# A change to a kernel

A Trainium2 kernel in raw Bass. Each change is traced through the code before it is run; then its result is given, and at the end why.

## The inputs

From the reference program:

~~~python
kernel_name = 'mk_adaln_d1_jaxref_r4_e992a8'
~~~

The reference program's inputs, by name, type and shape:

~~~text
L0_attn_x: float32 [2, 2048, 256]
L0_attn_Wq: float32 [256, 256]
L0_attn_bq: float32 [256]
L0_attn_Wk: float32 [256, 256]
L0_attn_bk: float32 [256]
L0_attn_Wv: float32 [256, 256]
L0_attn_bv: float32 [256]
L0_attn_Wo: float32 [256, 256]
L0_attn_bo: float32 [256]
L0_ffn_norm_gamma: float32 [256]
L0_ffn_slot_norm_gamma: float32 [256]
L0_ffn_slot_embeds: float32 [8, 128, 256]
L0_ffn_w1: float32 [8, 256, 1024]
L0_ffn_b1: float32 [8, 1024]
L0_ffn_w2: float32 [8, 1024, 256]
L0_ffn_b2: float32 [8, 256]
L0_c: float32 [2, 256]
L0_wmod: float32 [256, 1536]
~~~

## The kernel

This version passes the check below. Parts that the changes do not touch are left out, as marked.

~~~python
from contextlib import ExitStack
import concourse.bass as bass
from concourse import mybir
F32 = mybir.dt.float32
BF16 = mybir.dt.bfloat16
FP16 = mybir.dt.float16
I32 = mybir.dt.int32
U32 = mybir.dt.uint32
ALU = mybir.AluOpType
ACT = mybir.ActivationFunctionType
AX = mybir.AxisListType
P = 128
LN_EPS = 1e-5
GATE_MIN = 0.25
NORM_MIN = 1e-12
class Count:
    def __init__(self, base=0):
        self.base, self.n = base, 0
    def next(self):
        self.n += 1
        return self.base + self.n
class Area:
    def __init__(self, whole, start=0):
        self.whole, self.at = whole, start
# ... lines 25 to 37 left out
def row0(ap, i):
    names = "xyz"[:len(ap.shape) - 2]
    inner = " ".join(names)
    return ap[bass.ds(i, 1)].rearrange(f"o p {inner} -> (o p) {inner}")
def row(ap, i):
    names = "xyz"[:len(ap.shape) - 2]
    inner = " ".join(names)
    return ap[:, bass.ds(i, 1)].rearrange(f"p o {inner} -> p (o {names[0]}) {' '.join(names[1:])}")
def adaln_block(nc, x, Wq, bq, Wk, bk, Wv, bv, Wo, bo, gamma, slot_gamma, slot_embeds,
                w1, b1, w2, b2, c, wmod, out):
    B, L, D = x.shape
    E, S, _ = slot_embeds.shape
    HID = w1.shape[2]
    H = 16
    DH = D // H
    U = int(0.6 * 512)
    M = E * S
    NT = L // P
    DC = D // P
    HC = HID // P
    SCALE = 1.0 / DH ** 0.5
    RMS = D ** 0.5
    HALF = L // 2
    G = 4
    GW = G * P
    NG = NT // G
# ... lines 64 to 66 left out
    PAIRS = H // 2
# ... lines 68 to 76 left out
    opens = lambda u: u == 0 or UNITS[u - 1][0] < UNITS[u][0]
    LAST_FIRST_HALF = max(u for u in range(NU) if UNITS[u][2] == 0)
# ... lines 79 to 84 stand in the diff
    k_parts = [nc.dram_tensor(f"k_parts{b}", [3, D, KW], BF16).ap() for b in range(B)]
    heads_out = [nc.dram_tensor(f"heads_out{b}", [L * H, DH], F32).ap() for b in range(B)]
    mod_dram = nc.dram_tensor("mod_rows", [B, 6 * D], F32).ap()
    with ExitStack() as ctx:
        def sb(name, shape, dt=F32):
            return ctx.enter_context(nc.sbuf_tensor(name, shape, dt))
        def sem(name):
            return ctx.enter_context(nc.semaphore(name))
        PS = ctx.enter_context(nc.psum_tensor("psum", [P, 8, 512], F32))
        X = sb("x_res", [P, B, NT, D])
        Wqs, Wks, Wvs, Wos = (sb(n, [P, DC, D]) for n in ("Wq_sb", "Wk_sb", "Wv_sb", "Wo_sb"))
        WoG = sb("Wo_gated", [P, DC, D])
        boG = sb("bo_gated", [P, D])
        bqc, bkc = sb("bq_col", [P, DC]), sb("bk_col", [P, DC])
        bqB, bvB, boB = (sb(n, [P, D]) for n in ("bq_row", "bv_row", "bo_row"))
        gamB = sb("gamma_row", [P, D])
        modC = sb("mod_cols", [P, 2, DC, B])
        modR = sb("mod_rows_sb", [P, B, 4, D])
        SNT = sb("slots_T", [P, DC, M])
        b1s = sb("b1_cols", [P, E, HC])
        identF = sb("identF", [P, P])
# ... lines 106 to 113 left out
        stat6 = sb("stat6", [P, NT, 6])
        mv = sb("mean_var", [P, NT, 2])
        rs_v, rs_y, rs_a = sb("rs_v", [P, NT]), sb("rs_y", [P, NT]), sb("rs_a", [P, NT])
        rstd = sb("rstd", [P, NT])
        rms = sb("rms", [P, NT])
        ss = sb("sumsq", [P, NT])
# ... lines 120 to 124 left out
        XN = XN1[:, :, 0:D]
# ... lines 126 to 197 left out
        W1 = a.take([DC, HID])
        W2 = a.take([HC, D])
        B2 = a.take([D])
# ... lines 201 to 203 left out
        CM = a.take([M])
        AO = a.take([4, D])
        AT = a.take([2, D])
        sq = a.take([D])
# ... lines 208 to 213 left out
        Y = a.take([2, D])
# ... lines 215 to 218 left out
        nrm, z2, rz2 = (sb(n, [P, NT]) for n in ("nrm", "z2", "rz2"))
# ... lines 220 to 223 left out
        vstep, pstep = sem("vector_step"), sem("pool_step")
        consts_ready, sil_ready, mod_ready, mod_done = sem("consts_ready"), sem("sil_ready"), sem("mod_ready"), sem("mod_done")
        sn_ready, snT_ready, snT_done, setup_done = sem("sn_ready"), sem("snT_ready"), sem("snT_done"), sem("setup_done")
        var_ready, sqrt_done = sem("var_ready"), sem("sqrt_done")
# ... lines 228 to 236 left out
        wog_ready, ln1_ready = sem("wo_gated_ready"), sem("ln1_ready")
# ... lines 238 to 248 left out
        os_ready, oT_ready, oT_used, on_ready = sem("os_ready"), sem("oT_ready"), sem("oT_used"), sem("on_ready")
        pads_ready = sem("pads_ready")
# ... lines 251 to 256 stand in the diff
        w1_in, w2_in = sem("w1_in"), sem("w2_in")
        cmax_done, cmT_ready, diag_ready, mxb_ready, mxr_ready = (
# ... lines 259 to 262 left out
        e2_ready, e2x_ready, e2T_ready, y_ready, y_done = sem("e2_ready"), sem("e2x_ready"), sem("e2T_ready"), sem("y_ready"), sem("y_done")
# ... lines 264 to 268 left out
        heads_rows = [h.rearrange("(t p h) d -> t p (h d)", p=P, h=H) for h in heads_out]
        @block.sync
        def _(sp):
# ... lines 272 to 312 left out
            def head_to_sbuf(b, i, par):
                h0 = i * (2 * DH) + par * DH
                sp.wait_ge(base_ready, b * (H * NT) + i * 32 + (par + 1) * NT)
                at = 0
# ... lines 317 to 319 left out
                at = 0
# ... lines 321 to 334 left out
            def queries_to_sbuf(b, g):
                col = (g // 2) * GW + (g % 2) * HALF
                if g == 3:
                    sp.wait_ge(qnT_ready, b * NT + G)
                for cc in range(DC):
                    sp.dma_start(QG[:, g % 3, cc], q_parts[b][:, cc * P:(cc + 1) * P, col:col + GW].rearrange("r p n -> p r n")).then_inc(qg_in[g % 3], 16)
            def attention_keys(b):
                sp.wait_ge(pads_ready, 3 * (b + 1))
                with sp.Fori(0, PAIRS) as i:
                    for par in range(2):
                        h0 = i * (2 * DH) + par * DH
                        sp.wait_ge(k2_used, b * H + i * 2 + (par + 1))
                        at = 0
# ... lines 348 to 360 stand in the diff
                    sp.wait_ge(scattered[k], B * PAIRS * CH * 16)
# ... lines 362 to 374 stand in the diff
                        sp.wait_ge(y_done, b * NT + i * 2 + (par + 3))
                        sp.dma_start(row0(out_v[b], i * 2 + par), Y[:, par]).then_inc(y_out[par], 16)
# ... lines 377 to 380 left out
            for g in range(3):
                queries_to_sbuf(0, g)
            for u in range(NU):
                parts_to_dram(1, u)
                if u == share(G + 1)[-1]:
                    queries_to_sbuf(0, 3)
# ... lines 387 to 401 stand in the diff
                sp.wait_ge(y_out[par], B * (NT // 2) * 16)
            sp.wait_ge(zero_out, 64)
        @block.gpsimd
        def _(pool):
            g = nc.gpsimd
            ps = Count()
# ... lines 408 to 416 left out
            pool.wait_ge(pstep, ps.next())
# ... lines 418 to 427 left out
            def hdiff(b, i):
# ... lines 429 to 431 left out
                for cc in range(DC):
                    g.tensor_tensor(HD[:, cc].rearrange("p (a n) -> p a n", a=2), hT(2 * i + 1, cc), hT(2 * i, cc), ALU.subtract).then_inc(hd_ready, 1)
            def third_part(b, u):
                pool.wait_ge(part2_ready, b * NU + u + 1)
                g.tensor_tensor(SPL[:, u % SLOTS, 2], R1[:, u % 3], SPL[:, u % SLOTS, 1], ALU.subtract).then_inc(parts_ready, 1)
                if u % 10 == 0:
                    hdiff(b, u // 10)
            def normalised(b, k):
                pool.wait_ge(xT_ready, b * 8 + (k - 1) * 2)
                for j in range(G):
                    t = (k // 2) * G + (k % 2) * (NT // 2) + j
                    last = g.tensor_scalar(XH[:, k % 2, j], X[:, b, t], mv[:, t, 0:1], rstd[:, t:t + 1], ALU.subtract, ALU.mult)
                last.then_inc(xhat_ready, 1)
            def value_bias(b, t):
# ... lines 446 to 451 stand in the diff
                NMv = NM[:].rearrange("p t h r -> p (t h) r")
                g.tensor_copy(NMv[:, :, 0], nm).then_inc(pstep, 1)
                pool.wait_ge(pstep, ps.next())
                g.tensor_tensor(nmr, nm, NMv[:, :, 0], ALU.subtract).then_inc(pstep, 1)
                pool.wait_ge(pstep, ps.next())
                g.tensor_copy(NMv[:, :, 1], nmr).then_inc(pstep, 1)
                pool.wait_ge(pstep, ps.next())
                g.tensor_tensor(NMv[:, :, 2], nmr, NMv[:, :, 1], ALU.subtract).then_inc(nm_ready, 1)
# ... lines 460 to 525 left out
                    normalised(1, 3)
# ... lines 527 to 532 stand in the diff
            pads(1)
# ... lines 534 to 537 left out
        def _(act):
# ... lines 539 to 544 left out
            last.then_inc(ss_ready, 1)
            act.wait_ge(var_ready, 1)
            s.activation(rs_y[:], rs_v[:], ACT.Sqrt).then_inc(sqrt_done, 1)
# ... lines 548 to 584 left out
            def attend(b):
                def take_queries(i, par, n):
                    act.wait_ge(gathered, b * H + i * 2 + (n + 3))
                    s.activation(QS[0:TERMS + 5, par, 0:U], PS[0:TERMS + 5, 4, 0:U], ACT.Identity).then_inc(qs_ready, 1)
                def exps(i, par, gs):
                    for k in gs:
# ... lines 591 to 593 left out
                        slot = k % 4
                        s.activation(PX[:, slot, :, 0:U], PS[:, 2 * (k % 2):2 * (k % 2) + 2, 0:U], ACT.Exp, scale=SCALE).then_inc(p_ready, 1)
                take_queries(0, 0, 0)
                def act_head(i, par, more):
                    exps(i, par, range(0, 7))
                    if more:
                        take_queries(i, 1 - par, par + 1)
# ... lines 601 to 620 stand in the diff
                def turned(i, par, n):
                    act.wait_ge(xsT_ready, b * NT + i * 2 + (n + 1))
                    s.activation(XT[:, par], PS[:, par, 0:D].rearrange("p (c n) -> p c n", c=DC), ACT.Identity).then_inc(xt_ready, 1)
                def keep_logits(i, par):
                    act.wait_ge(lg_ready, b * NT + i * 2 + (par + 1))
                    s.activation(row(LS, i * 2 + par), PS[:, 2 + 2 * par:4 + 2 * par].rearrange("p a n -> p (a n)"), ACT.Identity).then_inc(lg_copied, 1)
# ... lines 627 to 634 left out
                for k in range(2):
                    act.wait_ge(mxb_ready, 2 * b + k + 1)
                    s.activation(MXR[:, k * 512:(k + 1) * 512], PS[:, 6 + k], ACT.Identity).then_inc(mxr_ready, 1)
# ... lines 638 to 641 left out
                    s.activation(E1[:, NT // 2:NT], E1[:, NT // 2:NT], ACT.Exp).then_inc(e1_ready, 1)
# ... lines 643 to 652 stand in the diff
                    s.activation(E2[:, par], LS[:, t] if isinstance(t, int) else row(LS, t), ACT.Exp, bias=nrm[:, bass.ds(t, 1)],
                                 accum_out=z2[:, bass.ds(t, 1)]).then_inc(e2_ready, 1)
                def combine_turned(i, par):
                    act.wait_ge(e2x_ready, b * NT + i * 2 + (par + 1))
                    act.wait_ge(y_ready, b * NT + i * 2 + (par + 1))
# ... lines 658 to 669 stand in the diff
            act.wait_ge(mod_in, 16 * 6)
# ... lines 671 to 684 left out
            maxima(1)
# ... lines 686 to 695 stand in the diff
            v = nc.vector
            vs = Count()
            def refine(n, out_, mult):
                a_, y_, v_ = rs_a[:, 0:n], rs_y[:, 0:n], rs_v[:, 0:n]
                v.reciprocal(a_, y_).then_inc(vstep, 1)
                dve.wait_ge(vstep, vs.next())
                v.tensor_tensor(a_, a_, v_, ALU.mult).then_inc(vstep, 1)
                dve.wait_ge(vstep, vs.next())
                v.tensor_tensor(a_, a_, y_, ALU.add).then_inc(vstep, 1)
                dve.wait_ge(vstep, vs.next())
                v.reciprocal(a_, a_).then_inc(vstep, 1)
                dve.wait_ge(vstep, vs.next())
                v.tensor_scalar(out_, a_, 2.0 * mult, None, ALU.mult).then_inc(vstep, 1)
                dve.wait_ge(vstep, vs.next())
            dve.wait_ge(sil_ready, 1)
            v.tensor_scalar(ce, ce, 1.0, None, ALU.add).then_inc(vstep, 1)
# ... lines 712 to 819 left out
            def maxima(b):
                def row_maximum(i, par, t):
# ... lines 822 to 825 left out
                    v.tensor_tensor_reduce(SC[:, t % 4], PS[:, 4 + 2 * (t % 2):6 + 2 * (t % 2)].rearrange("p a n -> p (a n)"), SC[:, t % 4], 1.0, -3.0e38,
                                           ALU.add, ALU.max, SMX[:, i * 2 + par, t:t + 1]).then_inc(max_done, 1)
# ... lines 828 to 833 stand in the diff
                v.tensor_scalar(negmax[:].rearrange("p t h -> p h t"), SMX, -1.0, None, ALU.mult)
                v.tensor_tensor(spars[:].rearrange("p t h -> p h t"), SMX, SMN, ALU.subtract).then_inc(vstep, 1)
                dve.wait_ge(vstep, vs.next())
# ... lines 837 to 844 left out
                dve.wait_ge(vstep, vs.next())
                spTf = spT.rearrange("p k n -> p (k n)")
                for q in range(ROUNDS):
                    for k in range(3):
                        last = v.tensor_scalar(cmpo[:, k], spTf, cand.bitcast(F32)[:, k:k + 1], 0.0, ALU.is_ge, ALU.add, accum_out=cnt[:, k:k + 1])
# ... lines 850 to 855 stand in the diff
                    v.tensor_reduce(picked, pick, AX.X, ALU.max).then_inc(vstep, 1)
                    v.tensor_scalar(steps, steps, 2, None, ALU.logical_shift_right).then_inc(vstep, 1)
                    vs.next()
                    dve.wait_ge(vstep, vs.next())
                    v.tensor_tensor(found, found, picked, ALU.bitwise_xor).then_inc(vstep, 1)
                    dve.wait_ge(vstep, vs.next())
                    v.tensor_tensor(cand, steps, found.to_broadcast([P, 3]), ALU.bitwise_xor).then_inc(vstep, 1)
                    dve.wait_ge(vstep, vs.next())
                thr = found.bitcast(F32)[:, 0:1]
                v.tensor_scalar(masks[:, 0], spT, thr, None, ALU.is_gt)
                v.tensor_scalar(masks[:, 1], spT, thr, None, ALU.is_equal).then_inc(masks_ready, 1)
# ... lines 867 to 872 stand in the diff
                v.tensor_copy(totS, PS[:, 7, H:2 * H]).then_inc(vstep, 1)
                dve.wait_ge(vstep, vs.next())
                th = lambda ap: ap.rearrange("p (t h) -> p t h", h=H)
                v.tensor_tensor(th(rA), th(PS[:, 6, NT * H:2 * NT * H]), totS.rearrange("p (o h) -> p o h", o=1).to_broadcast([P, NT, H]), ALU.add)
                v.tensor_tensor(rB, PS[:, 6, 0:NT * H], MK[:, 0], ALU.mult).then_inc(vstep, 1)
                dve.wait_ge(vstep, vs.next())
                v.tensor_tensor(rA, rA, MK[:, 1], ALU.mult).then_inc(vstep, 1)
                dve.wait_ge(vstep, vs.next())
                v.tensor_tensor(rA, rA, rB, ALU.add).then_inc(vstep, 1)
                dve.wait_ge(vstep, vs.next())
                v.tensor_tensor(rB, MK[:, 0], MK[:, 1], ALU.add).then_inc(vstep, 1)
                dve.wait_ge(vstep, vs.next())
                v.tensor_scalar(rB, rB, -float(2 * L), float(2 * L), ALU.mult, ALU.add).then_inc(vstep, 1)
                dve.wait_ge(vstep, vs.next())
                v.tensor_tensor(rank[:].rearrange("p t h -> p (t h)"), rA, rB, ALU.add).then_inc(rank_ready, 1)
                dve.wait_ge(rank_ready, b + 1)
            def attend(b):
# ... lines 890 to 896 left out
                def build(i, par, n):
# ... lines 898 to 902 left out
                    v.tensor_copy(SK[:, par, :, TERMS:TERMS + 3], NM[:, :, bass.ds(h, 1)].rearrange("p t o r -> p t (o r)")).then_inc(sk_ready, 1)
                def indices(i, par, n):
                    dve.wait_ge(idx_ready, b * H + i * 2 + (n + 1))
                    dve.wait_ge(scattered[par], b * (PAIRS * CH * 16) + (i * (CH * 16) + (n // 2) * CH * 16))
                    v.tensor_scalar(IDX[:, par], PS[:, 7, CH * P:CH * P + CH], hcol[:, bass.ds(i * 2 + n, 1)], None, ALU.add).then_inc(idx_used, 1)
# ... lines 908 to 910 left out
                def finish(i, par, n):
                    dve.wait_ge(oT_ready, b * H + i * 2 + (n + 1))
# ... lines 913 to 919 stand in the diff
                        build(i, par, par + 2)
                        onehot(i, par, par + 2)
                    if not first:
                        finish(i, 1 - par, par - 1)
                    indices(i, par, par)
                    take_out(i, par)
# ... lines 926 to 930 left out
                for par in range(2):
# ... lines 932 to 985 stand in the diff
                    t = i * 2 + n
                    v.scalar_tensor_tensor(out=XS[:, par], in0=XN[:, t] if isinstance(t, int) else row(XN, t), scalar=rms[:, bass.ds(t, 1)], in1=gamB[:],
                                           op0=ALU.mult, op1=ALU.mult).then_inc(xs_ready, 1)
                def maxima(i, par):
                    t = i * 2 + par
                    tile = LS[:, t] if isinstance(t, int) else row(LS, t)
                    dve.wait_ge(lg_copied, b * NT + i * 2 + (par + 3))
                    dve.wait_ge(cmax_done, b * (NT + 1) + i * 2 + (par + 1))
                    v.tensor_tensor(CM, CM, tile, ALU.max).then_inc(cmax_done, 1)
# ... lines 995 to 1031 left out
                def hidden(e):
                    dve.wait_ge(h_ready, b * E + e + 1)
                    dve.wait_ge(eo_ready, b * E + e)
                    v.tensor_tensor(HBs, PS[:, 2:4].rearrange("p a (j n) -> p (a j) n", n=P),
                                    b1s[:, bass.ds(e, 1)].rearrange("p o j -> p (o j)").rearrange("p (j o) -> p j o", o=1).to_broadcast([P, HC, P]),
                                    ALU.add).then_inc(hb_ready, 1)
# ... lines 1038 to 1045 left out
                n0 = vs.base + vs.n
                dve.wait_ge(mxr_ready, 2 * b + 1)
                dve.wait_ge(zero_out, 64)
# ... lines 1049 to 1070 stand in the diff
                    if UNITS[u][0] < NG - 1:
                        normalised(UNITS[u][0] + 1)
# ... lines 1073 to 1078 left out
            v.memset(rs_a[:], 0.0).then_inc(ln1_ready, 2)
            maxima(0)
            select(0)
# ... lines 1082 to 1091 stand in the diff
            mm, tr = nc.tensor.matmul, nc.tensor.transpose
            pe.sem_inc(k2_used, 2)
            pe.sem_inc(gathered, 2)
            pe.sem_inc(p_used, 2)
            pe.sem_inc(aoT_ready, 4)
# ... lines 1097 to 1100 left out
            pe.sem_inc(at_ready, 2)
            pe.sem_inc(x1_done, 2)
            pe.sem_inc(lg_copied, 2)
            pe.sem_inc(y_ready, 2)
            pe.sem_inc(y_done, 2)
# ... lines 1106 to 1168 left out
            def maxima(b):
# ... lines 1170 to 1198 left out
                with pe.Fori(0, PAIRS - 1) as i:
                    for par in range(2):
# ... lines 1201 to 1206 stand in the diff
                for k in range(2):
                    last = tr(PS[:, 6, k * P:(k + 1) * P], spf[:, k * P:(k + 1) * P], identF[:])
# ... lines 1209 to 1211 left out
                for q in range(ROUNDS):
                    pe.wait_ge(cnt_ready, b * ROUNDS + q + 1)
                    mm(PS[:, 7, 0:3], same_head[:], cnt[:, 0:3], start=True, stop=True).then_inc(tot_ready, 1)
                    natural(b, q)
                    if b == 0:
                        for u in share(q):
# ... lines 1218 to 1224 stand in the diff
                last.then_inc(mkT_ready, 1)
                pe.wait_ge(mk_ready, b + 1)
                for k in range(1, NT):
                    w = (NT - k) * H
                    mm(PS[:, 6].rearrange("p (g n) -> p g n", g=2)[:, :, k * H:NT * H], onesB[:], MK[:, :, 0:w], start=(k == 1), stop=False, skip_group_check=True)
                mm(PS[:, 6], below[:], MK.rearrange("p g n -> p (g n)"), start=False, stop=True, skip_group_check=True)
# ... lines 1231 to 1234 left out
            def attend(b):
# ... lines 1236 to 1303 left out
                pe_head(PAIRS - 1, 0, False, 1)
                pe_head(PAIRS - 1, 1, False, 0)
                turn(PAIRS - 1, 1)
# ... lines 1307 to 1331 stand in the diff
                    for cc in range(DC):
                        last = tr(PS[:, par, cc * P:(cc + 1) * P], XS[:, par, cc * P:(cc + 1) * P], identF[:])
# ... lines 1334 to 1372 left out
                def hidden(e):
# ... lines 1374 to 1378 left out
                    pe.wait_ge(w1_in, b * (E * 16) + e * 16 + 16)
                    pe.wait_ge(hb_ready, b * E + e)
                    pe.wait_ge(slt_ready, b * E + e + 1)
                    for j in range(HC):
                        for cc in range(DC):
                            last = mm(PS[:, 2 + j // 4, (j % 4) * P:(j % 4 + 1) * P], W1[:, cc, j * P:(j + 1) * P], SLT[:, cc], start=(cc == 0), stop=(cc == DC - 1))
                    last.then_inc(h_ready, 1)
# ... lines 1386 to 1396 stand in the diff
                    for e in range(E):
                        last = tr(PS[:, 2 * par + e // 4, (e % 4) * P:(e % 4 + 1) * P], E2[:, par, e * P:(e + 1) * P], identF[:])
                    last.then_inc(e2x_ready, 1)
                def mix(i, par):
                    pe.wait_ge(e2T_ready, b * NT + i * 2 + (par + 1))
                    pe.wait_ge(y_done, b * NT + i * 2 + (par + 1))
                    for e in range(E):
                        last = mm(PS[:, 4 + par, 0:D], E2T[:, par, e], EO[:, e], start=(e == 0), stop=(e == E - 1))
                    last.then_inc(y_ready, 1)
# ... lines 1406 to 1426 left out
            pe.wait_ge(resid_ready, B * NU)
            pe.wait_ge(kbarp_ready, B)
            pe.wait_ge(qn_ready, NT)
            attend(0)
            maxima(1)
# ... lines 1432 to 1442 stand in the diff
        'L0_ffn_w1', 'L0_ffn_b1', 'L0_ffn_w2', 'L0_ffn_b2', 'L0_c', 'L0_wmod']
_OUTS = [((2, 2048, 256), 'float32')]
# ... lines 1445 to 1461 left out
~~~

## The check

Each version is built for the chip and then run in the instruction-level simulator with its race detector on. The run must end, and the outputs must be finite and agree with the reference within bounds. A version can fail by a data race, a semaphore race, a deadlock, NaN or inf, wrong values, a read of memory that it has not written, or a refusal by the build. The simulator fills memory that was never written with NaN and refuses most reads of bytes that still belong to an earlier tile.

## Change 1, to the kernel above

~~~diff
--- before.py
+++ after.py
@@ -79,6 +79,7 @@
     K2 = K1 + HALF
     KW = K2 + HALF
     share = lambda q: range(q * NU // ROUNDS, (q + 1) * NU // ROUNDS)
+    tiles_of_head = lambda h: () if h < 2 else (h - 2,) if h < H - 2 else (NT - 4 + 2 * (h % 2), NT - 3 + 2 * (h % 2))
     token_tile = lambda t: (t // G // 2) * G + (t // G % 2) * (NT // 2) + t % G
     assert (B, L, D, S, HID, NT * H) == (2, 2048, 256, P, 1024, 256) and UP % 2 == 0
     q_parts = [nc.dram_tensor(f"q_parts{b}", [3, D, L], BF16).ap() for b in range(B)]
@@ -251,6 +252,7 @@
         scattered = [sem(f"scattered{i}") for i in range(2)]
         ao_in = [sem(f"ao_in{i}") for i in range(4)]
         aoT_ready, at_ready, wo_ready, x1_done = sem("aoT_ready"), sem("at_ready"), sem("wo_ready"), sem("x1_done")
+        boG_ready, x_biased = sem("bo_gated_ready"), sem("x_biased")
         xh2_ready, h2_ready, ss_ready = sem("xh2_ready"), sem("h2_ready"), sem("ss_ready")
         xs_ready, xsT_ready, xt_ready, lg_ready, xn_ready = sem("xs_ready"), sem("xsT_ready"), sem("xt_ready"), sem("lg_ready"), sem("xn_ready")
         lg_copied = sem("lg_copied")
@@ -348,13 +350,15 @@
                         for n in (3, 2, 1):
                             sp.dma_start(K2S[par][at:at + n * DH, :], k_parts[b][0:n, bass.ds(h0, DH), K1:KW]).then_inc(k2_in[par], 16)
                             at += n * DH
-            def heads_to_sbuf(b, n0, n1):
+            def head_rows(b, t):
+                n = (4, 2)[b]
+                sp.wait_ge(aoT_ready, b * NT + t + 5 - n)
+                sp.dma_start(AO[:, t % n], heads_rows[b][t]).then_inc(ao_in[t % n], 16)
+            def first_rows(b):
                 for k in range(2):
                     sp.wait_ge(scattered[k], (b + 1) * PAIRS * CH * 16)
-                with sp.Fori(n0, n1) as i:
-                    for j in range(4):
-                        sp.wait_ge(aoT_ready, b * NT + i * 4 + (j + 1))
-                        sp.dma_start(AO[:, j], row0(heads_rows[b], i * 4 + j)).then_inc(ao_in[j], 16)
+                for t in range((4, 2)[b]):
+                    head_rows(b, t)
             def weights(b):
                 sp.wait_ge(oT_used, B * H)
                 for k in range(2):
@@ -362,13 +366,16 @@
                 if b:
                     for par in range(2):
                         sp.wait_ge(y_out[par], b * (NT // 2) * 16)
-                with sp.Fori(0, E) as e:
+                for e in range(E):
                     sp.wait_ge(h_ready, b * E + e)
-                    sp.dma_start(W1, row0(w1.rearrange("e (c p) n -> e p c n", p=P), e)).then_inc(w1_in, 16)
+                    sp.dma_start(W1, w1[e].rearrange("(c p) n -> p c n", p=P)).then_inc(w1_in, 16)
                     sp.wait_ge(eo_ready, b * E + e)
-                    sp.dma_start(W2, row0(w2.rearrange("e (j p) n -> e p j n", p=P), e)).then_inc(w2_in, 16)
+                    sp.dma_start(W2, w2[e].rearrange("(j p) n -> p j n", p=P)).then_inc(w2_in, 16)
+                    if b == 0 and e < E - 1:
+                        for par in range(2):
+                            head_rows(1, 2 * e + 2 + par)
                     sp.wait_ge(eo_done, b * E + e)
-                    sp.dma_start(B2, b2[bass.ds(e, 1), :].to_broadcast([P, D])).then_inc(w2_in, 16)
+                    sp.dma_start(B2, b2[e:e + 1, :].to_broadcast([P, D])).then_inc(w2_in, 16)
             def results(b):
                 with sp.Fori(0, NT // 2) as i:
                     for par in range(2):
@@ -387,15 +394,17 @@
             attention_keys(0)
             first_heads(1)
             other_heads(1)
-            for g in range(NG):
+            for g in range(3):
                 queries_to_sbuf(1, g)
             sp.wait_ge(base_ready, 2 * NT + B * H * NT)
-            heads_to_sbuf(0, 0, NT // 4)
+            first_rows(0)
+            queries_to_sbuf(1, 3)
+            for t in range(4, NT):
+                head_rows(0, t)
             attention_keys(1)
-            heads_to_sbuf(1, 0, 1)
+            first_rows(1)
             weights(0)
             results(0)
-            heads_to_sbuf(1, 1, NT // 4)
             weights(1)
             results(1)
             for par in range(2):
@@ -446,6 +455,11 @@
                 tt = token_tile(t)
                 pool.wait_ge(v_copied, b * NT + t + 1)
                 g.tensor_tensor(V[:, tt, :, 0:DH], V[:, tt, :, 0:DH], bvB[:].rearrange("p (h d) -> p h d", h=H), ALU.add).then_inc(v_done, 1)
+            def output_bias(b):
+                gated = (boB, boG)[b]
+                g.tensor_tensor(gated[:], boB[:], modR[:, b, 0], ALU.mult).then_inc(boG_ready, 1)
+                pool.wait_ge(boG_ready, B - b)
+                g.tensor_tensor(X[:, b], X[:, b], gated[:].rearrange("p (o d) -> p o d", o=1).to_broadcast([P, NT, D]), ALU.add).then_inc(x_biased, 1)
             def shifts(b):
                 pool.wait_ge(sp_ready, b + 1)
                 nm = negmax[:].rearrange("p t h -> p (t h)")
@@ -527,6 +541,8 @@
             pool.wait_ge(qk_ready, B * NU)
             pads(0)
             attend(0)
+            for b in reversed(range(B)):
+                output_bias(b)
             shifts(1)
             for t in range(NT):
                 value_bias(1, t)
@@ -601,20 +617,25 @@
                     exps(i, par, range(7, 8))
                 for h in range(H):
                     act_head(h // 2, h % 2, h < H - 1)
-            def project_heads(b):
-                act.wait_ge(oT_used, H * (b + 1))
-                with act.Fori(0, NT // 2) as i:
-                    for par in range(2):
-                        act.wait_ge(aoT_ready, b * NT + i * 2 + (par + 5))
-                        s.activation(AT[:, par], PS[:, par, 0:D], ACT.Identity).then_inc(at_ready, 1)
-                act.wait_ge(var_ready, 4 + 2 * b)
+                    if b == 1:
+                        if h == 1:
+                            root(4)
+                        for t in tiles_of_head(h - 1):
+                            square(0, t)
+                if b == 1:
+                    for t in tiles_of_head(H - 1):
+                        square(0, t)
+                    root(5)
+            def take_heads(b, t, i=0):
+                act.wait_ge(aoT_ready, b * NT + i * 2 + (t + 5))
+                s.activation(AT[:, t % 2], PS[:, 5 if b else 2 + t % 2, 0:D], ACT.Identity).then_inc(at_ready, 1)
+            def root(n):
+                act.wait_ge(var_ready, n)
                 s.activation(rs_y[:], rs_v[:], ACT.Sqrt).then_inc(sqrt_done, 1)
-                with act.Fori(0, NT) as t:
-                    act.wait_ge(h2_ready, b * NT + t + 1)
-                    act.wait_ge(ss_ready, b * NT + t + 1)
-                    s.activation(sq, row(XN, t), ACT.Square, accum_out=ss[:, bass.ds(t, 1)]).then_inc(ss_ready, 1)
-                act.wait_ge(var_ready, 5 + 2 * b)
-                s.activation(rs_y[:], rs_v[:], ACT.Sqrt).then_inc(sqrt_done, 1)
+            def square(b, t):
+                act.wait_ge(h2_ready, b * NT + t + 1)
+                act.wait_ge(ss_ready, b * NT + t + 1)
+                s.activation(sq, XN[:, t], ACT.Square, accum_out=ss[:, t:t + 1]).then_inc(ss_ready, 1)
             def experts(b):
                 for k in range(2):
                     act.wait_ge(scattered[k], B * PAIRS * CH * 16)
@@ -643,10 +664,16 @@
                 def gelu(e):
                     act.wait_ge(hb_ready, b * E + e + 1)
                     s.activation(HBs, HBs, ACT.Gelu).then_inc(hg_ready, 1)
+                def rows_turned(e):
+                    if b == 0:
+                        for par in range(2):
+                            take_heads(1, par, e)
                 dispatch(0, 0)
                 with act.Fori(0, E - 1) as e:
                     dispatch(e, 1)
+                    rows_turned(e)
                     gelu(e)
+                rows_turned(E - 1)
                 gelu(E - 1)
                 def combine_exp(i, par, n):
                     t = i * 2 + n
@@ -658,12 +685,23 @@
                     s.activation(E2T[:, par].rearrange("p e n -> p (e n)"), PS[:, 2 * par:2 * par + 2].rearrange("p a n -> p (a n)"), ACT.Identity).then_inc(e2T_ready, 1)
                 act.wait_ge(eo_ready, (b + 1) * E)
                 act.wait_ge(eo_done, (b + 1) * E)
+                if b == 0:
+                    root(6)
                 combine_exp(0, 0, 0)
                 combine_exp(0, 1, 1)
-                with act.Fori(0, NT // 2 - 1) as i:
-                    for par in range(2):
-                        combine_turned(i, par)
-                        combine_exp(i, par, par + 2)
+                if b == 0:
+                    for t in range(NT - 2):
+                        combine_turned(t // 2, t % 2)
+                        combine_exp(t // 2, t % 2, t % 2 + 2)
+                        for k in range(2 * t, min(2 * t + 2, NT)):
+                            square(1, k)
+                        if t == NT // 2:
+                            root(7)
+                else:
+                    with act.Fori(0, NT // 2 - 1) as i:
+                        for par in range(2):
+                            combine_turned(i, par)
+                            combine_exp(i, par, par + 2)
                 for par in range(2):
                     combine_turned(NT // 2 - 1, par)
             deviations(0)
@@ -686,10 +724,9 @@
             for q in range(ROUNDS):
                 take_natural(1, q)
                 take_values(1, q)
-            project_heads(0)
+                take_heads(0, q)
             attend(1)
             experts(0)
-            project_heads(1)
             experts(1)
         @block.vector
         def _(dve):
@@ -828,6 +865,40 @@
                 for h in range(H):
                     for t in range(NT):
                         row_maximum(h // 2, h % 2, t)
+            def add_heads(b, t, i=0):
+                xt = X[:, b, t] if isinstance(i, int) else row(X[:, b], i * 2 + t)
+                at = stat6[:, t] if isinstance(i, int) else row(stat6[:], i * 2 + t)
+                if isinstance(i, int) and t == 0:
+                    dve.wait_ge(x_biased, B)
+                dve.wait_ge(wo_ready, b * NT + i * 2 + (t + 1))
+                v.tensor_tensor(xt, xt, PS[:, ((4, 6), (6, 7))[b][t % 2], 0:D], ALU.add).then_inc(x1_done, 1)
+                dve.wait_ge(x1_done, b * NT + i * 2 + (t + 3))
+                v.bn_stats(at, xt)
+            def spread(b):
+                v.memset(rs_a[:], 0.0).then_inc(vstep, 1)
+                dve.wait_ge(vstep, vs.next())
+                for t in range(NT):
+                    last = v.bn_aggr(mv[:, t], stat6[:, t])
+                last.then_inc(vstep, 1)
+                dve.wait_ge(vstep, vs.next())
+                v.tensor_scalar(rs_v[:], mv[:, :, 1], LN_EPS, None, ALU.add).then_inc(var_ready, 1)
+            def spread_roots(b):
+                dve.wait_ge(sqrt_done, 4 + 2 * b)
+                refine(NT, rstd[:], 1.0)
+            def second_norm(b, tiles):
+                for t in tiles:
+                    v.scalar_tensor_tensor(out=XN[:, t], in0=X[:, b, t], scalar=mv[:, t, 0:1], in1=modR[:, b, 2],
+                                           op0=ALU.subtract, op1=ALU.mult).then_inc(xh2_ready, 1)
+                for t in tiles:
+                    dve.wait_ge(xh2_ready, b * NT + t + 1)
+                    v.scalar_tensor_tensor(out=XN[:, t], in0=XN[:, t], scalar=rstd[:, t:t + 1], in1=modR[:, b, 1],
+                                           op0=ALU.mult, op1=ALU.add).then_inc(h2_ready, 1)
+            def row_norms(b):
+                v.memset(CM, -3.0e38).then_inc(cmax_done, 1)
+                dve.wait_ge(ss_ready, 1 + NT * (b + 1))
+                v.tensor_scalar(rs_v[:], ss[:], NORM_MIN * NORM_MIN, None, ALU.max).then_inc(var_ready, 1)
+                dve.wait_ge(sqrt_done, 5 + 2 * b)
+                refine(NT, rms[:], RMS)
             def select(b):
                 dve.wait_ge(relu_done, (b + 1) * (H * 17) + 2)
                 dve.wait_ge(max_done, (b + 1) * (H * NT) + 4)
@@ -850,6 +921,8 @@
                     last.then_inc(cnt_ready, 1)
                     if b == 0 and q:
                         split_units(1, share(q - 1))
+                    if b == 1 and q > 1:
+                        add_heads(0, q - 2)
                     dve.wait_ge(tot_ready, b * ROUNDS + q + 1)
                     v.scalar_tensor_tensor(out=pick, in0=PS[:, 7, 0:3], scalar=U - 0.5, in1=steps, op0=ALU.is_ge, op1=ALU.mult).then_inc(vstep, 1)
                     dve.wait_ge(vstep, vs.next())
@@ -867,6 +940,9 @@
                 if b == 0:
                     split_units(1, share(ROUNDS - 1))
                     second_part(1, NU - 1)
+                else:
+                    for t in range(NT - 2, NT):
+                        add_heads(0, t)
                 dve.wait_ge(mkT_ready, b + 1)
                 v.tensor_copy(MK.rearrange("p g n -> p (g n)"), PS[:, 6].bitcast(BF16)[:, 0:4 * P]).then_inc(mk_ready, 1)
                 dve.wait_ge(prefix_ready, b + 1)
@@ -913,7 +989,7 @@
                     v.tensor_reduce(OR, PS[:, 7, 0:CH * P].rearrange("p (j g d) -> p j d g", g=4, d=32)[:, :, 0:DH + 1], AX.X, ALU.add).then_inc(oT_used, 1)
                     dve.wait_ge(oT_used, b * H + i * 2 + (n + 1))
                     v.reciprocal(ORr, OR[:, :, DH]).then_inc(vstep, 1)
-                    dve.wait_ge(vstep, i * 2 + (vs.base + vs.n + n + 1))
+                    dve.wait_ge(vstep, vs.next() if b else i * 2 + (vs.base + vs.n + n + 1))
                     v.tensor_tensor(ON[:, par], OR[:, :, 0:DH], ORr.rearrange("p (j o) -> p j o", o=1).to_broadcast([P, CH, DH]), ALU.mult).then_inc(on_ready, 1)
                 def dve_head(i, par, first, last):
                     if not last:
@@ -932,54 +1008,26 @@
                     build(0, par, par)
                     onehot(0, par, par)
                 for cc in range(DC):
-                    v.tensor_tensor(WoG[:, cc], Wos[:, cc], modR[:, b, 0], ALU.mult)
-                v.tensor_tensor(boG[:], boB[:], modR[:, b, 0], ALU.mult).then_inc(wog_ready, 1)
-                dve_head(0, 0, True, False)
-                dve_head(0, 1, False, False)
-                with dve.Fori(1, PAIRS - 1) as i:
-                    for par in range(2):
-                        dve_head(i, par, False, False)
-                dve_head(PAIRS - 1, 0, False, True)
-                dve_head(PAIRS - 1, 1, False, True)
-                finish(PAIRS - 1, 1, 1)
-                vs = Count(vs.base + vs.n + H)
-            def project_heads(b):
-                nonlocal vs
-                n0 = vs.base + vs.n
-                with dve.Fori(0, NT // 2) as i:
-                    for par in range(2):
-                        xt = row(X[:, b], i * 2 + par)
-                        v.tensor_tensor(xt, xt, boG[:], ALU.add).then_inc(vstep, 1)
-                        dve.wait_ge(vstep, i * 2 + (n0 + par + 1))
-                        dve.wait_ge(wo_ready, b * NT + i * 2 + (par + 1))
-                        v.tensor_tensor(xt, xt, PS[:, 2 + par, 0:D], ALU.add).then_inc(x1_done, 1)
-                        dve.wait_ge(x1_done, b * NT + i * 2 + (par + 3))
-                        v.bn_stats(row(stat6[:], i * 2 + par), xt)
-                vs = Count(n0 + NT)
-                v.memset(rs_a[:], 0.0).then_inc(vstep, 1)
-                dve.wait_ge(vstep, vs.next())
-                for t in range(NT):
-                    last = v.bn_aggr(mv[:, t], stat6[:, t])
-                last.then_inc(vstep, 1)
-                dve.wait_ge(vstep, vs.next())
-                v.tensor_scalar(rs_v[:], mv[:, :, 1], LN_EPS, None, ALU.add).then_inc(var_ready, 1)
-                dve.wait_ge(sqrt_done, 4 + 2 * b)
-                refine(NT, rstd[:], 1.0)
-                with dve.Fori(0, NT // 2) as i:
-                    for par in range(2):
-                        t = i * 2 + par
-                        v.scalar_tensor_tensor(out=row(XN, t), in0=row(X[:, b], t), scalar=mv[:, bass.ds(t, 1), 0], in1=modR[:, b, 2],
-                                               op0=ALU.subtract, op1=ALU.mult).then_inc(xh2_ready, 1)
-                    for par in range(2):
-                        t = i * 2 + par
-                        dve.wait_ge(xh2_ready, b * NT + i * 2 + (par + 1))
-                        v.scalar_tensor_tensor(out=row(XN, t), in0=row(XN, t), scalar=rstd[:, bass.ds(t, 1)], in1=modR[:, b, 1],
-                                               op0=ALU.mult, op1=ALU.add).then_inc(h2_ready, 1)
-                v.memset(CM, -3.0e38).then_inc(cmax_done, 1)
-                dve.wait_ge(ss_ready, 1 + NT * (b + 1))
-                v.tensor_scalar(rs_v[:], ss[:], NORM_MIN * NORM_MIN, None, ALU.max).then_inc(var_ready, 1)
-                dve.wait_ge(sqrt_done, 5 + 2 * b)
-                refine(NT, rms[:], RMS)
+                    last = v.tensor_tensor(WoG[:, cc], Wos[:, cc], modR[:, b, 0], ALU.mult)
+                last.then_inc(wog_ready, 1)
+                if b == 1:
+                    spread(0)
+                    for h in range(H):
+                        dve_head(h // 2, h % 2, h == 0, h >= H - 2)
+                        if h == 2:
+                            spread_roots(0)
+                        second_norm(0, tiles_of_head(h))
+                    finish(PAIRS - 1, 1, 1)
+                else:
+                    dve_head(0, 0, True, False)
+                    dve_head(0, 1, False, False)
+                    with dve.Fori(1, PAIRS - 1) as i:
+                        for par in range(2):
+                            dve_head(i, par, False, False)
+                    dve_head(PAIRS - 1, 0, False, True)
+                    dve_head(PAIRS - 1, 1, False, True)
+                    finish(PAIRS - 1, 1, 1)
+                    vs = Count(vs.base + vs.n + H)
             def experts(b):
                 nonlocal vs
                 def xn_tile(i, par, n):
@@ -1049,22 +1097,47 @@
                 shift0(0, 0)
                 dve.wait_ge(mxr_ready, 2 * b + 2)
                 dve_expert(0, True, False)
+                if b == 0:
+                    for par in range(2):
+                        add_heads(1, par)
                 with dve.Fori(1, E - 1) as e:
                     dve_expert(e, False, False)
+                    if b == 0:
+                        for par in range(2):
+                            add_heads(1, par, e)
                 dve_expert(E - 1, False, True)
+                if b == 0:
+                    for t in range(NT - 2, NT):
+                        add_heads(1, t)
+                    vs = Count(n0 + 2 * E - 1)
+                    spread(1)
+                    n0 = vs.base + vs.n + 1 - 2 * E
                 expert_out(E - 1, 0)
                 vs = Count(n0 + 2 * E)
-                n0 = vs.base + vs.n
-                with dve.Fori(0, NT // 2) as i:
-                    for par in range(2):
-                        t = i * 2 + par
-                        dve.wait_ge(e2_ready, b * NT + i * 2 + (par + 1))
-                        v.reciprocal(rz2[:, bass.ds(t, 1)], z2[:, bass.ds(t, 1)]).then_inc(vstep, 1)
-                        dve.wait_ge(vstep, i * 2 + (n0 + par + 1))
-                        dve.wait_ge(y_ready, b * NT + i * 2 + (par + 3))
+                if b == 0:
+                    spread_roots(1)
+                def result(i, par, step):
+                    t = i * 2 + par
+                    dve.wait_ge(e2_ready, b * NT + i * 2 + (par + 1))
+                    v.reciprocal(rz2[:, bass.ds(t, 1)], z2[:, bass.ds(t, 1)]).then_inc(vstep, 1)
+                    dve.wait_ge(vstep, step)
+                    dve.wait_ge(y_ready, b * NT + i * 2 + (par + 3))
+                    if b or not isinstance(i, int) or i:
                         dve.wait_ge(y_out[par], b * (NT // 2 * 16) + i * 16)
-                        v.scalar_tensor_tensor(out=Y[:, par], in0=PS[:, 4 + par, 0:D], scalar=rz2[:, bass.ds(t, 1)], in1=row(X[:, b], t), op0=ALU.mult, op1=ALU.add).then_inc(y_done, 1)
-                vs = Count(n0 + NT)
+                    v.scalar_tensor_tensor(out=Y[:, par], in0=PS[:, 4 + par, 0:D], scalar=rz2[:, bass.ds(t, 1)], in1=row(X[:, b], t), op0=ALU.mult, op1=ALU.add).then_inc(y_done, 1)
+                if b == 0:
+                    for t in range(NT):
+                        if t < NT // 2:
+                            second_norm(1, (2 * t, 2 * t + 1))
+                        result(t // 2, t % 2, vs.next())
+                        if t == NT // 2 - 1:
+                            row_norms(1)
+                else:
+                    n0 = vs.base + vs.n
+                    with dve.Fori(0, NT // 2) as i:
+                        for par in range(2):
+                            result(i, par, i * 2 + (n0 + par + 1))
+                    vs = Count(n0 + NT)
             normalised(0)
             for u in range(NU):
                 if opens(u):
@@ -1082,10 +1155,9 @@
             attend(0)
             maxima(1)
             select(1)
-            project_heads(0)
             attend(1)
+            row_norms(0)
             experts(0)
-            project_heads(1)
             experts(1)
         @block.tensor
         def _(pe):
@@ -1201,6 +1273,24 @@
                         pe_maxima(i, par, False)
                 pe_maxima(PAIRS - 1, 0, False)
                 pe_maxima(PAIRS - 1, 1, True)
+            def turn_heads(b, t, i=0):
+                if b:
+                    pe.wait_ge(ao_in[t % 2], NT // 4 * 16 + i * 16 + (t // 2 * 16 + 16))
+                else:
+                    pe.wait_ge(ao_in[t % 4], t // 4 * 16 + 16)
+                pe.wait_ge(at_ready, b * NT + i * 2 + (t + 1 + b))
+                slot = AO[:, t % (4, 2)[b]]
+                for cc in range(DC):
+                    last = tr(PS[:, 5 if b else 2 + t % 2, cc * P:(cc + 1) * P], slot[:, cc * P:(cc + 1) * P], identF[:])
+                last.then_inc(aoT_ready, 1)
+            def project_tile(b, t, i=0):
+                if isinstance(i, int) and t == 0:
+                    pe.wait_ge(wog_ready, b + 1)
+                pe.wait_ge(at_ready, b * NT + i * 2 + (t + 3))
+                pe.wait_ge(x1_done, b * NT + i * 2 + (t + 1))
+                for cc in range(DC):
+                    last = mm(PS[:, ((4, 6), (6, 7))[b][t % 2], 0:D], AT[:, t % 2, cc * P:(cc + 1) * P], WoG[:, cc], start=(cc == 0), stop=(cc == DC - 1))
+                last.then_inc(wo_ready, 1)
             def select(b):
                 pe.wait_ge(sp_ready, b + 1)
                 spf = spars[:].rearrange("p t h -> p (t h)")
@@ -1218,7 +1308,14 @@
                             unit(1, u)
                     else:
                         value_tile(1, q)
+                        turn_heads(0, q)
+                        if q:
+                            project_tile(0, q - 1)
+                if b == 1:
+                    project_tile(0, NT - 1)
                 pe.wait_ge(masks_ready, b + 1)
+                if b == 1:
+                    pe.wait_ge(x1_done, NT + 2)
                 mT = PS[:, 6].bitcast(BF16)
                 for k in range(4):
                     last = tr(mT[:, k * P:(k + 1) * P], masks[:, k // 2, k % 2], identB[:])
@@ -1307,25 +1404,6 @@
                 pe.wait_ge(p_ready, (b + 1) * 128 + 2)
                 pe.wait_ge(idx_used, (b + 1) * H)
                 pe.wait_ge(oT_used, (b + 1) * H)
-            def project_heads(b):
-                pe.wait_ge(wog_ready, b + 1)
-                with pe.Fori(0, NT // 4) as i:
-                    for h2 in range(2):
-                        for par in range(2):
-                            j = h2 * 2 + par
-                            pe.wait_ge(ao_in[j], b * (NT // 4 * 16) + i * 16 + 16)
-                            pe.wait_ge(at_ready, b * NT + i * 4 + (j + 1))
-                            for cc in range(DC):
-                                last = tr(PS[:, par, cc * P:(cc + 1) * P], AO[:, j, cc * P:(cc + 1) * P], identF[:])
-                            last.then_inc(aoT_ready, 1)
-                        for par in range(2):
-                            j = h2 * 2 + par
-                            pe.wait_ge(at_ready, b * NT + i * 4 + (j + 3))
-                            pe.wait_ge(x1_done, b * NT + i * 4 + (j + 1))
-                            for cc in range(DC):
-                                last = mm(PS[:, 2 + par, 0:D], AT[:, par, cc * P:(cc + 1) * P], WoG[:, cc], start=(cc == 0), stop=(cc == DC - 1))
-                            last.then_inc(wo_ready, 1)
-                pe.wait_ge(x1_done, NT * (b + 1) + 2)
             def experts(b):
                 def turn_tile(i, par, n):
                     pe.wait_ge(xs_ready, b * NT + i * 2 + (n + 1))
@@ -1386,11 +1464,23 @@
                 pe.wait_ge(xn_ready, NT * (b + 1))
                 pe.wait_ge(lg_copied, NT * (b + 1) + 2)
                 slots(0)
+                if b == 0:
+                    for par in range(2):
+                        turn_heads(1, par)
                 hidden(0)
+                if b == 0:
+                    for par in range(2):
+                        project_tile(1, par)
                 with pe.Fori(1, E) as e:
                     slots(e)
+                    if b == 0:
+                        for par in range(2):
+                            turn_heads(1, par, e)
                     outputs(e, 1)
                     hidden(e)
+                    if b == 0:
+                        for par in range(2):
+                            project_tile(1, par, e)
                 outputs(E - 1, 0)
                 def turn_weights(i, par, n):
                     pe.wait_ge(e2_ready, b * NT + i * 2 + (n + 1))
@@ -1432,11 +1522,9 @@
             select(1)
             pe.wait_ge(v_copied, B * NT)
             pe.wait_ge(qn_ready, B * NT)
-            project_heads(0)
             attend(1)
             experts(0)
             pe.wait_ge(y_done, NT + 2)
-            project_heads(1)
             experts(1)
 _INS = ['L0_attn_x', 'L0_attn_Wq', 'L0_attn_bq', 'L0_attn_Wk', 'L0_attn_bk', 'L0_attn_Wv', 'L0_attn_bv',
         'L0_attn_Wo', 'L0_attn_bo', 'L0_ffn_norm_gamma', 'L0_ffn_slot_norm_gamma', 'L0_ffn_slot_embeds',
~~~

### Trace

1. Hunks in the diff's order.
 - `tiles_of_head` maps a head to token tiles. `boG_ready` and `x_biased` are new semaphores.
 - SP: `head_rows`, `first_rows`; batch 0 uses four `AO` slots, batch 1 uses two. `weights` is unrolled and carries batch 1's rows. `queries_to_sbuf(1, 3)` moves.
 - Pool: `output_bias` writes `boG`, `boB` and `X`.
 - ACT: `take_heads`, `root`, `square` move into `select(1)`, `attend(1)` and `experts(0)`; banks 2, 3, 5.
 - DVE: `add_heads`, `spread`, `second_norm`, `row_norms`, `result`; banks 4, 6 for batch 0 and 6, 7 for batch 1; `vstep` counts change.
 - PE: `turn_heads`, `project_tile` replace `project_heads`.

2. `AO` slots. `pe.sem_inc(aoT_ready, 4)` seeds the count, so turn t of batch b brings it to 4+16b+t+1. Batch 0 waits `t + 1`: t=4 needs 5, turn 0, the last user of slot 0. Batch 1 waits 16+t+3: t=2 needs 21, its turn 0; t=0 needs 19, batch 0's turn 14, after slots 0 and 1 were last read by turns 12 and 13. Slots 0 and 1 receive four batch 0 rows each, 64, which is `NT // 4 * 16`. Batch 1 then waits 64+16e+16. `first_rows(1)` gives rows 0, 1 and e=0..6 gives 2..15. All rows are covered.

3. `AT` and turn banks. `at_ready` starts at 2. Batch 0 turn t waits t+1, so copy t-2 has emptied its bank. Batch 1 has only bank 5: turn t waits 18+t, all earlier copies. Could copy t overwrite `AT[t % 2]` under project t-2? Copy t waits for turn t, issued on PE after project t-2. The Trainium skill's TensorE page says matmuls complete in program order, so turn t's increment covers that read.

4. Projection. Project t waits x1_done 16b+t+1; with the seed 2 that is add t-2, the same bank's last reader. In round q the PE issues project q-1; DVE adds q-2. The DVE tail adds 14 and 15 (a `ROUNDS` of 16 is implied by `value_tile(1, q)` and the `v_copied` total `B * NT`). Project 15 needs x1_done 16, add 13, done in round 15. The PE then waits `NT + 2` = 18 before the mask transposes enter bank 6, closing the PSUM hazard there. Bank 6 also took `spars`: project 1 comes two rounds later, after count waits that follow the thresholds' use of `spT`. Banks of `natural` and `value_tile` are left out.

5. Is `X` biased before it is read back, and not before LN1 has finished? `pool.wait_ge(qk_ready, B * NU)` precedes `attend(0)` and then `output_bias`, so both batches' query and key projections are past. Batch 1 goes first into `boG`, waits boG_ready 1; batch 0 overwrites `boB` only after that read and waits 2. `add_heads` with t=0 waits `x_biased` 2. Pool touches only SBUF and both shapes are [P,16,256]. Pool's own wait for `modR` is not printed here; its `attend(0)` follows work from the other engines that comes after the setup.

6. `WoG`. DVE rewrites it in `attend(1)` after add 15 has waited wo_ready 16, so every batch 0 projection has read it. `last.then_inc(wog_ready, 1)` sits on the last write, and `project_tile` waits 1 and 2. In order.

7. `queries_to_sbuf(1, 3)` reuses `QG` slot 0 and waits qnT_ready 20. Could SP block the PE? Rows 0..3 are already sent by `first_rows(0)`, so rounds 0..3 complete their naturals and the wait is met; rows 4.. follow. No cycle.

8. Second norm inside `attend(1)`. `spread(0)` raises var_ready to 4; ACT's `root(4)` follows head 1; DVE's `spread_roots(0)` follows head 2, which needs nothing later from ACT than head 2 itself. Tiles: heads 2..13 give 0..11, head 14 gives 12, 13 and head 15 gives 14, 15. ACT squares head h-1's tiles after head h; DVE wrote them after head h-1. `root(5)` is met by `row_norms(0)` after DVE's attention. Roots 4, 5, 6, 7 match sqrt_done 4..7.

9. `finish` waits `vs.next()` for b=1. `attend(0)` still advances by H, so each finish adds exactly one; unrolled, interleaved `spread_roots` advances the same counter in issue order. The counts agree. `sq` is now written during attention; its aliasing is fixed by lines left out, so it remains a risk.

10. `experts(0)` cycle test at e=3. PE: slots(3), turns 6 and 7, outputs of expert 2, hidden(3), projects 6 and 7. Rows 6 and 7 come from SP iteration 2 after eo_ready 2, given by PE iteration 2. Turn 7 needs copy 6, which ACT makes after `dispatch(3, 1)`; that appears to prepare expert 4's weights and needs slots(3), already issued. DVE's adds 4 and 5 precede project 6 without needing it. Last: `rows_turned(7)` and adds 14, 15. Banks 6 and 7 were copied to `MXR` before ACT's dispatch, and bank 5's logits are covered by the PE's `lg_copied` wait of `NT * (b + 1) + 2`.

11. `vstep` there. `Count(n0 + 2 * E - 1)` presumes one increment left for `expert_out(E - 1, 0)`. `spread(1)` adds two and `n0` becomes old n0+2, so the final expected value is old n0+2+16. `expert_out`'s body is left out; the arithmetic is consistent.

12. Combine of batch 0. DVE at t writes tiles 2t, 2t+1, then result t. ACT squares them after `combine_turned(t)`. At t=7 `row_norms(1)` needs ss_ready 33, all squares, done in ACT trip 7; `root(7)` in trip 8 needs y_ready 9, seed 2 plus mixes 0..6, which need only results through 4. No cycle. `XN` and `CM` of batch 0 have been consumed before `eo_ready` completes. The dropped `y_out` wait for i=0 was a wait for zero.

13. Every printed count closes. The riskiest new access is bank 6 shared by projection and mask transposes, closed by `pe.wait_ge(x1_done, NT + 2)`. Remaining risk lies in unprinted aliases (`sq`, `AT`) and bank choices. The forecast is a pass.

Verdict before the run: it passes the check (chance of passing: 75 in 100).

### Result

The version passed the check. It also gave the right result on a Trainium2 chip.

## Why change 1 passed

A near version failed with a data race:

~~~text
PsumBankConflict: PSUM bank conflict (core 0): Activation READ(psum) and the earlier PE WRITE(psum) both use PSUM bank 2, partitions 0-31, and nothing orders them: the earlier instruction is PE instruction #3805 and engine Activation is only synchronized with PE instructions through #3794.
Prior Instruction I-10613 :  PE Matmult out=[dt.float32@psum_set+1408:[[4096, 128], [1, 128]]] in=[dt.float32@identF_set:[[128, 128], [1, 128]], dt.float32@work_area_set+10624:[[12160, 128], [1, 128]]] start_tensor_calc=True stop_tensor_calc=True is_transpose=True tile_size=(128, 128) tile_position=(0, 0)  update:S[aoT_ready]++1
[cut]
~~~

From that version to this one:

~~~diff
--- before.py
+++ after.py
@@ -629,5 +629,5 @@
             def take_heads(b, t, i=0):
                 act.wait_ge(aoT_ready, b * NT + i * 2 + (t + 5))
-                s.activation(AT[:, t % 2], (PS[:, 2], PS[:, 5])[b][:, t % 2 * D:(t % 2 + 1) * D], ACT.Identity).then_inc(at_ready, 1)
+                s.activation(AT[:, t % 2], PS[:, 5 if b else 2 + t % 2, 0:D], ACT.Identity).then_inc(at_ready, 1)
             def root(n):
                 act.wait_ge(var_ready, n)
@@ -1279,8 +1279,8 @@
                 else:
                     pe.wait_ge(ao_in[t % 4], t // 4 * 16 + 16)
-                pe.wait_ge(at_ready, b * NT + i * 2 + (t + 1))
+                pe.wait_ge(at_ready, b * NT + i * 2 + (t + 1 + b))
                 slot = AO[:, t % (4, 2)[b]]
                 for cc in range(DC):
-                    last = tr(PS[:, (2, 5)[b], t % 2 * D + cc * P:t % 2 * D + (cc + 1) * P], slot[:, cc * P:(cc + 1) * P], identF[:])
+                    last = tr(PS[:, 5 if b else 2 + t % 2, cc * P:(cc + 1) * P], slot[:, cc * P:(cc + 1) * P], identF[:])
                 last.then_inc(aoT_ready, 1)
             def project_tile(b, t, i=0):
~~~

The easiest place to break is the turned head rows, where PE writes a bank that ACT copies from one tile behind. `at_ready` starts at 2 through `pe.sem_inc(at_ready, 2)`. The batch 0 wait of `t + 1` therefore proves only copies 0 to t-2, leaving copy t-1 possibly still reading when turn t writes.

That is safe because the banks alternate: `PS[:, 5 if b else 2 + t % 2, ...]` puts turns t and t-1 in banks 2 and 3. Batch 1 has bank 5 alone, so its wait `b * NT + i * 2 + (t + 1 + b)` becomes 18+t, which proves copies 0 to t-1.

The near version put both parities into halves of one bank, `(2, 5)[b]` at column `t % 2 * D`, with the lower wait. Its message names a PE transpose that increments `aoT_ready`. Offset 1408 is bank 2, column 384, the second chunk of an odd turn. The ACT reader is likely copy t-1 of the other half; the message does not identify that instruction. Disjoint columns did not help. The message and the Trainium skill's PSUM page both treat different engines on one bank and quadrant as colliding. Batch 1's bank 5 carried the same fault by the code; the message shows only bank 2.

The trace in hindsight. The forecast was right. Step 3 decided it: "copy t-2 has emptied its bank" for batch 0 and "turn t waits 18+t, all earlier copies" for batch 1 are exactly the two corrections that separate this version from the near one. Step 13 ranked the bank 6 sharing above these turn banks as the riskiest access, yet the near run failed on the turn banks.

Step 10's "appears to prepare expert 4's weights", step 7's naturals, step 11's `expert_out` and step 12's claim that `XN` and `CM` were consumed rest on left-out bodies. Steps 9 and 13 left the aliases of `sq` and `AT` open, and the early writes of `XN` were not checked for aliasing. The simulator pass found no such race there, and the chip run gave the right result.

To carry over. When copies out of PSUM are pipelined with the next PE writes, count from the seeded semaphore which copy the wait proves finished. Where the accesses share a quadrant, a wait that trails by two needs two separate banks, not two column halves of one; a single bank then needs a wait for the immediately preceding copy.
